# A change to a kernel

A Trainium2 kernel in raw Bass. Each change is traced through the code before it is run; then its result is given, and at the end why.

## The inputs

The reference program's inputs, by name, type and shape:

~~~text
L0_attn_x: float32 [4, 1024, 128]
L0_attn_wq: float32 [128, 128]
L0_attn_wk: float32 [128, 128]
L0_attn_wv: float32 [128, 128]
L0_attn_wo: float32 [128, 128]
L0_attn_bo: float32 [128]
L0_ffn_router_w: float32 [8, 128]
L0_ffn_w1: float32 [8, 256, 128]
L0_ffn_b1: float32 [8, 256]
L0_ffn_w2: float32 [8, 128, 256]
L0_ffn_b2: float32 [8, 128]
~~~

## The kernel

This version passes the check below. Parts that the changes do not touch are left out, as marked.

~~~python
from contextlib import ExitStack
import concourse.bass as bass
from concourse import mybir
P = 128
F32 = mybir.dt.float32
F32R = mybir.dt.float32r
ALU = mybir.AluOpType
ACT = mybir.ActivationFunctionType
AX_X = mybir.AxisListType.X
ds = bass.ds
LN_EPS = 1e-5
DEN_EPS = 1e-6
BELOW_ALL = -3.0e38
def attention_moe_program(nc, x, wqkT, wvT, woT, bo, routerT, w1T, b1T, w2T, b2T, out):
    B, S, D = x.shape
    E = routerT.shape[1]
    F = w1T.shape[1] // E
    FC = F // P
    TPB = S // P
    HALF = TPB // 2
    NH = 16
    DH = D // NH
    HW = HALF * P
    STEPS = 2 * E
    assert D == P and HW == 512 and TPB * E <= P and TPB == 8
    with ExitStack() as ctx:
        def sb(name, shape, dt=F32):
            return ctx.enter_context(nc.sbuf_tensor(name, shape, dt))
        def ps(name, shape):
            return ctx.enter_context(nc.psum_tensor(name, shape, F32))
        def sem(name):
            return ctx.enter_context(nc.semaphore(name))
# ... lines 33 to 38 left out
        w1_lo = sb("w1_lo", [P, E * F], F32R)
        b1_sb = sb("b1_sb", [P, E * FC])
        w2_hi = sb("w2_hi", [P, E * F], F32R)
        w2_lo = sb("w2_lo", [P, E * F], F32R)
        b2_sb = sb("b2_sb", [P, E])
        ident = sb("ident", [P, P])
        ones = sb("ones", [P, P])
        head_mask = sb("head_mask", [P, P])
# ... lines 47 to 88 left out
        combine_all = sb("combine_all", [P, 2, E, HW])
        hidden = sb("hidden", [P, 2, FC, HW])
        hidden_hi = sb("hidden_hi", [P, 2, FC, HW], F32R)
        hidden_lo = sb("hidden_lo", [P, 2, FC, HW], F32R)
        scaled = sb("scaled", [P, 2, HW])
        acc = sb("acc", [P, 2, HW])
        w1_sb = combine_all[:, 0, 0:4, :].rearrange("p e t -> p (e t)")
        w2_sb = combine_all[:, 1, 0:4, :].rearrange("p e t -> p (e t)")
        combine_dram = nc.dram_tensor("combine_dram", [B * TPB * E, P], F32, kind="Internal").ap()
        work = [ps("work0", [P, 512]), ps("work1", [P, 512])]
        small_ps = ps("small_ps", [P, 512])
        h_ps = [[ps(f"h_ps{s}{c}", [P, 512]) for c in range(FC)] for s in range(2)]
        y_ps = ps("y_ps", [P, 512])
# ... lines 102 to 107 left out
        NAMES = """w_attn w1_in w2_in w_small consts zeros w1_split w2_split passed
            parts_done moments_done var_done ln1_rstd_done ln1_mean_done xn1_done bo_added
            xn1T_ps xn1T_done qk_ps exp_done clamped qkf_done k_sum_done knT_sum ksum_ps_done sums_done
            kvT_ps_done kvT_done w_ps_done w_done q_ksum_done den_sum den_done rden_done qs_done qsT_ps qsT_done x1_ps x1_done
            ln2_rstd_done xn2_done xn2T_ps xn2T_done xn2_lo_done
            logit_done route gap_done tanh_done combine_done combT_done combT_copied comb_stored comb_in0 comb_in1
            h_done gelu_done lo_done y_done scaled_done acc_done outT_done out_done out_stored""".split()
        s = {n: sem(n) for n in NAMES}
        x_in = [sem(f"x_in{b}") for b in range(B)]
        def counted(eng, name, n):
            eng.wait_ge(s[name], n + 1)
        def wait_apart(eng, name, value):
            eng.wait_ge(s[name], value)
            eng.sem_inc(s["passed"], 1)
        def token_cols(b, j, n):
            return ds((b * TPB + j) * P, n * P)
        def past_first(b):
            return not isinstance(b, int) or b > 0
        x_dram = x.rearrange("b (p j) d -> b p (j d)", j=TPB)
        out_dram = out.rearrange("b (p j) d -> b p (j d)", j=TPB)
        def spread_combine(sp, b, half):
            src = combine_dram[ds(b * (TPB * E) + half * HALF * E, HALF * E), :]
            src = src.rearrange("(j e) p -> e j p", e=E)
            for e in range(E):
                sp.dma_start(combine_all[:, half, e, :].rearrange("q (j p) -> q j p", p=P),
                             src[e:e + 1].broadcast_to([P, HALF, P])).then_inc(s[f"comb_in{half}"], 16)
        def store_out(sp, b, half):
            counted(sp, "out_done", b * 2 + half + 1)
            if isinstance(b, int):
                dst = out_dram[b][:, half * HALF * D:(half + 1) * HALF * D]
            else:
                dst = out_dram[ds(b, 1)].rearrange("o p n -> (o p) n")[:, half * HALF * D:(half + 1) * HALF * D]
            sp.dma_start(dst, x_sb[:, token_cols(b, half * HALF, HALF)]).then_inc(s["out_stored"], 16)
        def store_combine(sp, b):
            sp.wait_ge(s["combT_copied"], b + 1)
            sp.dma_start(combine_dram[ds(b * (TPB * E), TPB * E), :], combineT[:, :]).then_inc(s["comb_stored"], 16)
            sp.wait_ge(s["comb_stored"], b * 16 + 16)
        def dve_stats(b, tiles):
            for j in tiles:
                last = nc.vector.bn_stats(parts[:, j, :], x_sb[:, token_cols(b, j, 1)])
            if tiles[-1] == TPB - 1:
                last.then_inc(s["parts_done"], 1)
        def dve_moments(dve, use):
            wait_apart(dve, "parts_done", use + 1)
            for j in range(TPB):
                last = nc.vector.bn_aggr(moments[:, j, :], parts[:, j, :])
            last.then_inc(s["moments_done"], 1)
        def pool_rstd(pool, use, rstd, done):
            wait_apart(pool, "moments_done", use + 1)
            nc.gpsimd.tensor_scalar(var_eps[:, :], moments[:, :, 1], LN_EPS, None, ALU.add).then_inc(s["var_done"], 1)
            pool.wait_ge(s["var_done"], use + 1)
            nc.gpsimd.tensor_tensor(rstd, var_eps[:, :], minus_half[:, :], ALU.pow).then_inc(s[done], 1)
        def dve_norm1(dve, b):
            for j in range(TPB):
                t = ds(b * TPB + j, 1)
                last = nc.vector.tensor_scalar(xn1[:, j, :], x_sb[:, token_cols(b, j, 1)], ln1_mean[:, t], ln1_rstd[:, t],
                                               ALU.subtract, ALU.mult)
                if j % HALF == HALF - 1:
                    last.then_inc(s["xn1_done"], 1)
        def dve_norm2(dve, b, half):
            if half == 0:
                dve.wait_ge(s["ln2_rstd_done"], b + 1)
            for j in range(half * HALF, (half + 1) * HALF):
                last = nc.vector.tensor_scalar(xn2[:, j, :], x_sb[:, token_cols(b, j, 1)], moments[:, j, 0:1],
                                               ln2_rstd[:, j:j + 1], ALU.subtract, ALU.mult)
            last.then_inc(s["xn2_done"], 1)
        def pe_transpose_half(dst, src, half):
            for j in range(HALF):
                last = nc.tensor.transpose(dst[:, j * P:(j + 1) * P], src[:, half * HALF + j, :], ident[:, :])
            return last
        def pe_norm1_transposed(pe, b, h):
            pe.wait_ge(s["xn1_done"], b * 2 + h + 1)
            if past_first(b):
                pe.wait_ge(s["xn2_lo_done"], b * 2 - 1 + h)
            pe_transpose_half(work[h], xn1, h).then_inc(s["xn1T_ps"], 1)
        def pe_queries_keys(pe, b, u):
# ... lines 184 to 189 left out
            for i in range(2):
                j = (2 * u + i) % HALF
                last = nc.tensor.matmul(work[u % 2][:, i * 2 * D:(i + 1) * 2 * D], xn1T[:, u // 2, j * P:(j + 1) * P],
                                        wqk_sb[:, :], start=True, stop=True)
            last.then_inc(s["qk_ps"], 1)
        def pe_key_tokens(pe, b, half):
            pe.wait_ge(s["qkf_done"], b * 4 + 2 * half + 2)
            if half == 0 and past_first(b):
                pe.wait_ge(s["combT_copied"], b)
                if not isinstance(b, int):
                    counted(pe, "out_done", b * 2 - 2)
            for j in range(half * HALF, (half + 1) * HALF):
                last = nc.tensor.matmul(knT_ps, xn1[:, j, :], qkf[:, j, 1, :], start=(j == 0), stop=(j == TPB - 1))
            last.then_inc(s["knT_sum"], 1)
        def pe_key_sum(pe, b):
            pe.wait_ge(s["k_sum_done"], b * 4 + 4)
            nc.tensor.matmul(ksum_ps, ones[:, :], k_tiles[:, :], start=True, stop=True).then_inc(s["ksum_ps_done"], 1)
        def pe_kvT(pe, b):
            pe.wait_ge(s["sums_done"], b + 1)
            nc.tensor.matmul(kvT_ps, wv_sb[:, :], sums[:, 0, :], start=True, stop=True).then_inc(s["kvT_ps_done"], 1)
        def pe_w(pe, b):
            pe.wait_ge(s["kvT_done"], b + 1)
            nc.tensor.matmul(w_ps, kvT_heads[:, :], wo_sb[:, :], start=True, stop=True).then_inc(s["w_ps_done"], 1)
        def pe_qs_transposed(pe, b, h):
            pe.wait_ge(s["qs_done"], b * 2 + h + 1)
            pe_transpose_half(work[h], qs, h).then_inc(s["qsT_ps"], 1)
        def pe_project(pe, b, h):
            pe.wait_ge(s["qsT_done"], b * 2 + h + 1)
            if h == 0:
                pe.wait_ge(s["w_done"], b + 1)
            for j in range(HALF):
                last = nc.tensor.matmul(work[h][:, j * P:(j + 1) * P], qsT[:, h, j * P:(j + 1) * P], w_batch[:, :],
                                        start=True, stop=True)
            last.then_inc(s["x1_ps"], 1)
        def pe_norm2_transposed(pe, b, h):
            pe.wait_ge(s["xn2_done"], b * 2 + h + 1)
            pe_transpose_half(work[h], xn2, h).then_inc(s["xn2T_ps"], 1)
        def pe_router(pe, b):
# ... lines 228 to 230 left out
            for t in range(TPB):
                last = nc.tensor.matmul(logit_ps[:, t * E:(t + 1) * E], xn2T[:, t * P:(t + 1) * P], router_sb[:, :],
                                        start=True, stop=True)
            last.then_inc(s["logit_done"], 1)
        def pe_combine_transposed(pe, b):
            wait_apart(pe, "combine_done", b + 1)
            nc.tensor.transpose(combT_ps, combine[:, :, :].rearrange("p j e -> p (j e)"), ident[:, :])\
                .then_inc(s["combT_done"], 1)
        def act_norm1_copy(act, b, h):
            act.wait_ge(s["xn1T_ps"], b * 2 + h + 1)
            nc.scalar.activation(xn1T[:, h, :], work[h][:, :], ACT.Copy).then_inc(s["xn1T_done"], 1)
        def act_exp(act, b, u):
            act.wait_ge(s["qk_ps"], b * 4 + u + 1)
            if u >= 2 or past_first(b):
                act.wait_ge(s["qkf_done"], b * 4 + u - 1)
            nc.scalar.activation(exp_qk[:, u % 2, :], work[u % 2][:, :], ACT.Exp).then_inc(s["exp_done"], 1)
        def act_sums_copy(act, b):
            act.wait_ge(s["ksum_ps_done"], b + 1)
            nc.scalar.activation(sums[:, :, :].rearrange("p a d -> p (a d)"), small_ps[:, 0:2 * D], ACT.Copy)\
                .then_inc(s["sums_done"], 1)
        def act_w_copy(act, b):
            act.wait_ge(s["w_ps_done"], b + 1)
            nc.scalar.activation(w_batch[:, :], w_ps, ACT.Copy).then_inc(s["w_done"], 1)
        def act_qs_copy(act, b, h):
            act.wait_ge(s["qsT_ps"], b * 2 + h + 1)
            nc.scalar.activation(qsT[:, h, :], work[h][:, :], ACT.Copy).then_inc(s["qsT_done"], 1)
        def act_norm2_copies(act, b, h):
            act.wait_ge(s["xn2T_ps"], b * 2 + h + 1)
            nc.scalar.activation(xn2_hi[:, token_cols(b, h * HALF, HALF)], work[h][:, :], ACT.Copy)
            nc.scalar.activation(xn2T[:, h * HW:(h + 1) * HW], work[h][:, :], ACT.Copy).then_inc(s["xn2T_done"], 1)
        def act_tanh(act, b):
            act.wait_ge(s["gap_done"], b + 1)
            nc.scalar.activation(tanh_gap[:, :], gap[:, :], ACT.Tanh, scale=0.5).then_inc(s["tanh_done"], 1)
        def act_combine_copy(act, b):
            act.wait_ge(s["combT_done"], b + 1)
            if past_first(b):
                act.wait_ge(s["comb_stored"], b * 16)
            nc.scalar.activation(combineT[:, :], combT_ps, ACT.Copy).then_inc(s["combT_copied"], 1)
        def pool_key_pairs(pool, b, half):
            pool.wait_ge(s["qkf_done"], b * 4 + 2 * half + 2)
            j = half * HALF
            nc.gpsimd.tensor_tensor(k_pairs[:, half, :, :], qkf[:, j:j + 2, 1, :], qkf[:, j + 2:j + 4, 1, :], ALU.add)\
                .then_inc(s["k_sum_done"], 1)
# ... lines 274 to 280 left out
        def pool_add_bo(pool, b):
            pool.wait_ge(s["xn1_done"], b * 2 + 2)
            cols = x_sb[:, token_cols(b, 0, TPB)].rearrange("p (j d) -> p j d", d=D)
            nc.gpsimd.tensor_tensor(cols, cols, bo_sb[:, :].unsqueeze(1).broadcast_to([P, TPB, D]), ALU.add)\
                .then_inc(s["bo_added"], 1)
        def dve_features(dve, b, u):
            e = exp_qk[:, u % 2, :]
            dve.wait_ge(s["exp_done"], b * 4 + u + 1)
            nc.vector.tensor_scalar(e, e, 1.0, None, ALU.min).then_inc(s["clamped"], 1)
            dve.wait_ge(s["clamped"], b * 4 + u + 1)
            nc.vector.scalar_tensor_tensor(qkf[:, 2 * u:2 * u + 2, :, :].rearrange("p j a d -> p (j a d)"), work[u % 2][:, :],
                                           0.0, e, ALU.max, ALU.add).then_inc(s["qkf_done"], 1)
        def dve_kvT(dve, b):
            dve.wait_ge(s["kvT_ps_done"], b + 1)
            nc.vector.tensor_tensor(kvT_heads[:, :], kvT_ps, head_mask[:, :], ALU.mult).then_inc(s["kvT_done"], 1)
        def dve_den(dve, b, h):
            if h == 0:
                dve.wait_ge(s["sums_done"], b + 1)
            t = slice(h * HALF, (h + 1) * HALF)
            nc.vector.tensor_tensor(q_ksum[:, h, :].rearrange("p (j d) -> p j d", d=D), qkf[:, t, 0, :],
                                    sums[:, 1, :].unsqueeze(1).broadcast_to([P, HALF, D]), ALU.mult).then_inc(s["q_ksum_done"], 1)
            dve.wait_ge(s["q_ksum_done"], b * 2 + h + 1)
            nc.vector.reduce_sum(den[:, h * HALF * NH:(h + 1) * HALF * NH],
                                 q_ksum[:, h, :].rearrange("p (m e) -> p m e", e=DH), AX_X).then_inc(s["den_sum"], 1)
        def dve_rden(dve, b):
            dve.wait_ge(s["den_sum"], b * 2 + 2)
            nc.vector.tensor_scalar(den[:, :], den[:, :], DEN_EPS, None, ALU.add).then_inc(s["den_done"], 1)
            dve.wait_ge(s["den_done"], b + 1)
            nc.vector.reciprocal(rden[:, :], den[:, :]).then_inc(s["rden_done"], 1)
        def dve_qs(dve, b, h):
            if h == 0:
# ... lines 312 to 314 left out
            nc.vector.tensor_tensor(qs[:, t, :].rearrange("p j (n e) -> p j n e", e=DH),
                                    qkf[:, t, 0, :].rearrange("p j (n e) -> p j n e", e=DH),
                                    r.broadcast_to([P, HALF, NH, DH]), ALU.mult).then_inc(s["qs_done"], 1)
        def dve_x1(dve, b, h):
            dve.wait_ge(s["x1_ps"], b * 2 + h + 1)
            if h == 0:
                dve.wait_ge(s["bo_added"], b + 1)
            cols = x_sb[:, token_cols(b, h * HALF, HALF)]
            nc.vector.tensor_tensor(cols, work[h][:, :], cols, ALU.add).then_inc(s["x1_done"], 1)
        def dve_norm2_lo(dve, b, h):
            cols = token_cols(b, h * HALF, HALF)
            dve.wait_ge(s["xn2T_done"], b * 2 + h + 1)
            nc.vector.tensor_tensor(xn2_lo[:, cols], work[h][:, :], xn2_hi[:, cols].bitcast(F32), ALU.subtract)\
                .then_inc(s["xn2_lo_done"], 1)
        ROUTE = 14
        def dve_route(dve, b):
            count = [0]
            def landed(ins):
                count[0] += 1
                ins.then_inc(s["route"], 1)
                dve.wait_ge(s["route"], b * ROUTE + count[0])
            def over_experts(a):
                return a[:, :].unsqueeze(2).broadcast_to([P, TPB, E])
            V = nc.vector
            dve.wait_ge(s["logit_done"], b + 1)
            landed(V.tensor_copy(logits[:, :, :].rearrange("p j e -> p (j e)"), logit_ps))
            def choose(values, top, chosen):
                landed(V.reduce_max(top[:, :], values[:, :, :], AX_X))
                landed(V.tensor_tensor(rt_a[:, :, :], values[:, :, :], over_experts(top), ALU.is_equal))
                landed(V.tensor_tensor(rt_a[:, :, :], rt_a[:, :, :], rank[:, :, :], ALU.mult))
                landed(V.reduce_max(best[:, :], rt_a[:, :, :], AX_X))
                landed(V.tensor_tensor(chosen[:, :, :], rt_a[:, :, :], over_experts(best), ALU.is_equal))
            choose(logits, top1, first)
            landed(V.scalar_tensor_tensor(rt_b[:, :, :], first[:, :, :], BELOW_ALL, logits[:, :, :], ALU.mult, ALU.add))
            choose(rt_b, top2, second)
            V.tensor_tensor(gap[:, :], top1[:, :], top2[:, :], ALU.subtract).then_inc(s["gap_done"], 1)
            dve.wait_ge(s["tanh_done"], b + 1)
            V.tensor_scalar(prob1[:, :], tanh_gap[:, :], 0.5, 0.5, ALU.mult, ALU.add)
            landed(V.tensor_scalar(prob2[:, :], tanh_gap[:, :], -0.5, 0.5, ALU.mult, ALU.add))
            V.tensor_tensor(first[:, :, :], first[:, :, :], over_experts(prob1), ALU.mult)
            landed(V.tensor_tensor(second[:, :, :], second[:, :, :], over_experts(prob2), ALU.mult))
            V.tensor_tensor(combine[:, :, :], first[:, :, :], second[:, :, :], ALU.add).then_inc(s["combine_done"], 1)
            assert count[0] == ROUTE
        def pe_hidden(pe, b, i):
            n = b * STEPS + i
            h, e = divmod(i, E)
            if e == 0:
                pe.wait_ge(s["xn2_lo_done"], b * 2 + h + 1)
            if i >= 2 or past_first(b):
                counted(pe, "gelu_done", (n - 1) * FC)
            cols = token_cols(b, h * HALF, HALF)
            for c in range(FC):
                w = slice((e * FC + c) * P, (e * FC + c + 1) * P)
                dst = h_ps[i % 2][c][:, :]
                nc.tensor.matmul(dst, w1_hi[:, w], xn2_hi[:, cols], start=True, stop=False)
                nc.tensor.matmul(dst, w1_lo[:, w], xn2_hi[:, cols], start=False, stop=False)
                nc.tensor.matmul(dst, w1_hi[:, w], xn2_lo[:, cols], start=False, stop=True).then_inc(s["h_done"], 1)
        def act_gelu(act, b, i):
            n = b * STEPS + i
            if i >= 2 or past_first(b):
                counted(act, "y_done", n - 1)
            for c in range(FC):
                act.wait_ge(s["h_done"], n * FC + c + 1)
                k = (i % E) * FC + c
                for dst in (hidden, hidden_hi):
                    last = nc.scalar.activation(dst[:, i % 2, c, :], h_ps[i % 2][c][:, :], ACT.Gelu, bias=b1_sb[:, k:k + 1])
                last.then_inc(s["gelu_done"], 1)
        def dve_hidden_lo(dve, b, i):
            n = b * STEPS + i
            counted(dve, "gelu_done", (n + 1) * FC)
            lo, hi, all_ = (a[:, i % 2, :, :].rearrange("p c t -> p (c t)") for a in (hidden_lo, hidden_hi, hidden))
            nc.vector.tensor_tensor(lo, all_, hi.bitcast(F32), ALU.subtract).then_inc(s["lo_done"], 1)
        def pe_output(pe, b, i):
            n = b * STEPS + i
            e = i % E
            counted(pe, "scaled_done", n)
            for c in range(FC):
                w = slice((e * FC + c) * P, (e * FC + c + 1) * P)
                nc.tensor.matmul(y_ps[:, :], w2_hi[:, w], hidden_hi[:, i % 2, c, :], start=(c == 0), stop=False)
                nc.tensor.matmul(y_ps[:, :], w2_lo[:, w], hidden_hi[:, i % 2, c, :], start=False, stop=False)
            pe.wait_ge(s["lo_done"], n + 1)
            for c in range(FC):
                w = slice((e * FC + c) * P, (e * FC + c + 1) * P)
                last = nc.tensor.matmul(y_ps[:, :], w2_hi[:, w], hidden_lo[:, i % 2, c, :], start=False, stop=(c == FC - 1))
            last.then_inc(s["y_done"], 1)
        def dve_scale(dve, b, i):
            n = b * STEPS + i
            h, e = divmod(i, E)
            counted(dve, "y_done", n + 1)
            if e == 0:
                dve.wait_ge(s[f"comb_in{h}"], (b + 1) * E * 16)
                counted(dve, "outT_done", b * 2)
            if e in (1, 2) and (h or past_first(b)):
                counted(dve, "acc_done", (b * 2 + h) * (E - 1))
            if e > 2:
                counted(dve, "acc_done", (b * 2 + h) * (E - 1) + e - 2)
            dst = acc[:, h, :] if e == 0 else scaled[:, e % 2, :]
            nc.vector.scalar_tensor_tensor(dst, y_ps[:, :], b2_sb[:, e:e + 1], combine_all[:, h, e, :], ALU.add, ALU.mult)\
                .then_inc(s["scaled_done"], 1)
        def pool_sum(pool, b, i):
            h, e = divmod(i, E)
            if e == 0:
                return
            counted(pool, "scaled_done", b * STEPS + i + 1)
            if e > 1:
                counted(pool, "acc_done", (b * 2 + h) * (E - 1) + e - 1)
            nc.gpsimd.tensor_tensor(acc[:, h, :], acc[:, h, :], scaled[:, e % 2, :], ALU.add).then_inc(s["acc_done"], 1)
        def pe_out_transposed(pe, b, h):
            counted(pe, "acc_done", (b * 2 + h + 1) * (E - 1))
            for j in range(HALF):
                last = nc.tensor.transpose(small_ps[:, j * P:(j + 1) * P], acc[:, h, j * P:(j + 1) * P], ident[:, :])
            last.then_inc(s["outT_done"], 1)
        def dve_out(dve, b, h):
            counted(dve, "outT_done", b * 2 + h + 1)
            cols = x_sb[:, token_cols(b, h * HALF, HALF)]
            nc.vector.tensor_tensor(cols, small_ps[:, :], cols, ALU.add).then_inc(s["out_done"], 1)
        block = ctx.enter_context(nc.Block())
        @block.sync
        def _(sp):
            sp.dma_start(x_sb[:, token_cols(0, 0, TPB)], x_dram[0]).then_inc(x_in[0], 16)
            for dst, src in ((wqk_sb[:, :], wqkT), (wv_sb[:, :], wvT), (wo_sb[:, :], woT), (router_sb[:, :], routerT)):
                sp.dma_start(dst, src).then_inc(s["w_attn"], 16)
            sp.dma_start(w1_sb, w1T).then_inc(s["w1_in"], 16)
            sp.dma_start(x_sb[:, token_cols(1, 0, TPB)], x_dram[1]).then_inc(x_in[1], 16)
            sp.dma_start(w2_sb, w2T).then_inc(s["w2_in"], 16)
            for dst, src in ((bo_sb[:, :], bo.rearrange("(o d) -> o d", o=1).broadcast_to([P, D])), (b1_sb[:, :], b1T),
                             (b2_sb[:, :], b2T)):
                sp.dma_start(dst, src).then_inc(s["w_small"], 16)
            for b in range(2, B):
                sp.dma_start(x_sb[:, token_cols(b, 0, TPB)], x_dram[b]).then_inc(x_in[b], 16)
            store_combine(sp, 0)
            sp.wait_ge(s["w1_split"], 2)
            spread_combine(sp, 0, 0)
            sp.wait_ge(s["w2_split"], 2)
            spread_combine(sp, 0, 1)
            with sp.Fori(1, B) as b:
                store_combine(sp, b)
                for half in range(2):
                    counted(sp, "scaled_done", (b - 1) * STEPS + (half + 1) * E)
                    spread_combine(sp, b, half)
                    store_out(sp, b - 1, half)
            for half in range(2):
                store_out(sp, B - 1, half)
            sp.wait_ge(s["out_stored"], 2 * B * 16)
        @block.gpsimd
        def _(pool):
            g = nc.gpsimd
            pool.sem_inc(s["acc_done"], 1)
            g.memset(ident[:, :], 0.0)
            g.memset(head_mask[:, :], 1.0)
            g.memset(ones[:, :], 1.0)
            for e in range(E):
                g.memset(rank[:, :, e], float(E - e))
            g.memset(minus_half[:, :], -0.5).then_inc(s["zeros"], 1)
            pool.wait_ge(s["zeros"], 1)
            g.affine_select(out=ident[:, :], in_=ident[:, :], compare_op=ALU.not_equal, fill=1.0, base=0,
                            pattern=[[-1, P]], channel_multiplier=1)
            m = head_mask[:, :].rearrange("p (n e) -> p n e", e=DH)
            g.affine_select(out=m, in_=m, compare_op=ALU.is_ge, fill=0.0, base=0,
                            pattern=[[-DH, NH], [0, DH]], channel_multiplier=1).then_inc(s["zeros"], 1)
            pool.wait_ge(s["zeros"], 2)
            g.affine_select(out=m, in_=m, compare_op=ALU.is_ge, fill=0.0, base=DH - 1,
                            pattern=[[DH, NH], [0, DH]], channel_multiplier=-1).then_inc(s["consts"], 1)
            def lower(whole, hi, lo, split):
                pool.wait_ge(s[split], 1)
                g.tensor_tensor(lo[:, :], whole, hi[:, :].bitcast(F32), ALU.subtract).then_inc(s[split], 1)
            def rstd1(b):
                pool_rstd(pool, b, ln1_rstd[:, b * TPB:(b + 1) * TPB], "ln1_rstd_done")
            def experts(b, b_att):
                for i in range(STEPS):
                    if b_att is not None:
                        if i == 1:
                            pool_key_pairs(pool, b_att, 0)
                            pool_key_pairs(pool, b_att, 1)
                            pool_key_sum(pool, b_att)
                        if i == 3:
                            pool_add_bo(pool, b_att)
                        if i == 9:
                            pool_rstd(pool, b_att + B, ln2_rstd[:, :], "ln2_rstd_done")
                    pool_sum(pool, b, i)
            rstd1(0)
            rstd1(1)
            lower(w1_sb, w1_hi, w1_lo, "w1_split")
            pool_key_pairs(pool, 0, 0)
            pool_key_pairs(pool, 0, 1)
            pool_key_sum(pool, 0)
            pool.wait_ge(s["w_small"], 48)
            pool_add_bo(pool, 0)
            rstd1(2)
            rstd1(3)
            pool_rstd(pool, B, ln2_rstd[:, :], "ln2_rstd_done")
            lower(w2_sb, w2_hi, w2_lo, "w2_split")
            with pool.Fori(1, B) as b:
                experts(b - 1, b)
            experts(B - 1, None)
        @block.scalar
        def _(act):
            act.sem_inc(s["gelu_done"], 1)
            def upper(whole, hi, arrived, split):
                act.wait_ge(s[arrived], 16)
                nc.scalar.activation(hi[:, :], whole, ACT.Copy).then_inc(s[split], 1)
            def experts(b, b_att, more):
                for i in range(STEPS):
                    if i + 1 < STEPS:
                        act_gelu(act, b, i + 1)
                    elif more:
                        act_gelu(act, b + 1, 0)
                    if b_att is None:
                        continue
                    for h in range(2):
                        if i == 0:
                            act_norm1_copy(act, b_att, h)
                        if i == 6:
                            act_qs_copy(act, b_att, h)
                        if i == 10:
                            act_norm2_copies(act, b_att, h)
                    if i == 1:
                        for u in range(4):
                            act_exp(act, b_att, u)
                    if i == 3:
                        act_sums_copy(act, b_att)
                    if i == 4:
                        act_w_copy(act, b_att)
                    if i == 12:
                        act_tanh(act, b_att)
                        act_combine_copy(act, b_att)
            upper(w1_sb, w1_hi, "w1_in", "w1_split")
            act_norm1_copy(act, 0, 0)
            act_norm1_copy(act, 0, 1)
            for u in range(4):
                act_exp(act, 0, u)
            upper(w2_sb, w2_hi, "w2_in", "w2_split")
            act_sums_copy(act, 0)
            act_w_copy(act, 0)
            act_qs_copy(act, 0, 0)
            act_qs_copy(act, 0, 1)
            act_norm2_copies(act, 0, 0)
            act_norm2_copies(act, 0, 1)
            act.wait_ge(s["w_small"], 48)
            act_gelu(act, 0, 0)
            act_tanh(act, 0)
            act_combine_copy(act, 0)
            with act.Fori(1, B) as b:
                experts(b - 1, b, True)
            experts(B - 1, None, False)
        @block.vector
        def _(dve):
            dve.sem_inc(s["scaled_done"], 1)
            dve.sem_inc(s["out_done"], 1)
            def stats1(b):
                dve.wait_ge(x_in[b], 16)
                if b > 0:
                    dve.wait_ge(s["moments_done"], b)
                dve_stats(b, range(TPB))
            def moments1(b):
                if b > 0:
                    dve.wait_ge(s["ln1_rstd_done"], b)
                    dve.wait_ge(s["ln1_mean_done"], b)
                dve_moments(dve, b)
                dve.wait_ge(s["moments_done"], b + 1)
                nc.vector.tensor_copy(ln1_mean[:, b * TPB:(b + 1) * TPB], moments[:, :, 0]).then_inc(s["ln1_mean_done"], 1)
            def norm1(b):
                if isinstance(b, int):
                    dve.wait_ge(s["ln1_rstd_done"], b + 1)
                    dve.wait_ge(s["ln1_mean_done"], b + 1)
                else:
                    wait_apart(dve, "knT_sum", b * 2)
                dve_norm1(dve, b)
            def experts(b, b_att, more):
                for i in range(STEPS):
                    if b_att is not None and i == 0:
                        norm1(b_att)
                    if i + 1 < STEPS:
                        dve_hidden_lo(dve, b, i + 1)
                    elif more:
                        dve_hidden_lo(dve, b + 1, 0)
                    dve_scale(dve, b, i)
                    if i == 9:
                        dve_out(dve, b, 0)
                    if b_att is None:
                        continue
                    if i == 1:
                        for u in range(4):
                            dve_features(dve, b_att, u)
                    if i == 3:
                        dve_kvT(dve, b_att)
                        dve_den(dve, b_att, 0)
                    if i == 4:
                        dve_den(dve, b_att, 1)
                        dve_rden(dve, b_att)
                    if i == 5:
                        dve_qs(dve, b_att, 0)
                        dve_qs(dve, b_att, 1)
                    if i == 7:
                        dve_x1(dve, b_att, 0)
                        dve_x1(dve, b_att, 1)
                    if i == 8:
                        wait_apart(dve, "x1_done", b_att * 2 + 2)
                        dve_stats(b_att, range(TPB))
                        dve_moments(dve, b_att + B)
                    if i == 9:
                        dve_norm2(dve, b_att, 0)
                        dve_norm2(dve, b_att, 1)
                    if i == 10:
                        dve_norm2_lo(dve, b_att, 0)
                        dve_norm2_lo(dve, b_att, 1)
                    if i == 11:
                        dve_route(dve, b_att)
                dve_out(dve, b, 1)
            dve.wait_ge(s["consts"], 1)
            stats1(0)
            moments1(0)
# ... lines 627 to 648 left out
            dve_norm2(dve, 0, 1)
            dve_norm2_lo(dve, 0, 0)
            dve_norm2_lo(dve, 0, 1)
            dve_hidden_lo(dve, 0, 0)
            dve_route(dve, 0)
            with dve.Fori(1, B) as b:
                experts(b - 1, b, True)
            experts(B - 1, None, False)
        @block.tensor
        def _(pe):
            pe.sem_inc(s["y_done"], 1)
            pe.sem_inc(s["outT_done"], 1)
            def experts(b, b_att, more):
                for i in range(STEPS):
                    att = b_att is not None
                    if i + 2 < STEPS:
                        pe_hidden(pe, b, i + 2)
                    elif more:
                        pe_hidden(pe, b + 1, i + 2 - STEPS)
                    if att and i == 1:
                        pe_queries_keys(pe, b_att, 0)
                        pe_queries_keys(pe, b_att, 1)
                    if att and i == 2:
                        pe_key_tokens(pe, b_att, 0)
                    if att and i == 3:
                        pe_key_sum(pe, b_att)
                    if i == 9:
                        pe_out_transposed(pe, b, 0)
                    if att and i == 12:
                        pe_combine_transposed(pe, b_att)
                    pe_output(pe, b, i)
                    if not att:
                        continue
                    if i == 1:
                        pe_queries_keys(pe, b_att, 2)
                        pe_queries_keys(pe, b_att, 3)
                    if i == 2:
                        pe_key_tokens(pe, b_att, 1)
                    if i == 3:
                        pe_kvT(pe, b_att)
                    if i == 4:
                        pe_w(pe, b_att)
                    for h in range(2):
                        if i == 0:
                            pe_norm1_transposed(pe, b_att, h)
                        if i == 6:
                            pe_qs_transposed(pe, b_att, h)
                        if i == 7:
                            pe_project(pe, b_att, h)
                        if i == 10:
                            pe_norm2_transposed(pe, b_att, h)
                    if i == 11:
                        pe_router(pe, b_att)
                pe_out_transposed(pe, b, 1)
# ... lines 703 to 725 left out
def kernel(L0_attn_x, L0_attn_wq, L0_attn_wk, L0_attn_wv, L0_attn_wo, L0_attn_bo,
# ... lines 727 to 730 left out
    def c(a):
        return np.ascontiguousarray(a)
    x = np.asarray(L0_attn_x)
    E, F, D = L0_ffn_w1.shape
    FC = F // P
    arrays = {
# ... lines 737 to 742 left out
        "w1T": c(np.asarray(L0_ffn_w1).transpose(2, 0, 1).reshape(D, E * F)),
        "b1T": c(np.asarray(L0_ffn_b1).reshape(E, FC, P).transpose(2, 0, 1).reshape(P, E * FC)),
        "w2T": c(np.asarray(L0_ffn_w2).reshape(E, D, FC, P).transpose(3, 0, 2, 1).reshape(P, E * FC * D)),
        "b2T": c(np.asarray(L0_ffn_b2).T),
    }
    nc = bacc.Bacc("TRN2", target_bir_lowering=False, num_devices=1)
    args = [nc.dram_tensor(f"in_{n}", a.shape, mybir.dt.from_np(a.dtype), kind="ExternalInput").ap()
            for n, a in arrays.items()]
    out = nc.dram_tensor("out", x.shape, F32, kind="ExternalOutput").ap()
# ... lines 752 to 755 left out
~~~

## The check

Each version is built for the chip and then run in the instruction-level simulator with its race detector on. The run must end, and the outputs must be finite and agree with the reference within bounds. A version can fail by a data race, a semaphore race, a deadlock, NaN or inf, wrong values, a read of memory that it has not written, or a refusal by the build. The simulator fills memory that was never written with NaN and refuses most reads of bytes that still belong to an earlier tile. The race detector takes semaphore waits and drains, with what follows from them, as order. Queue order serves between TensorE's matmuls and transposes, except in the row-tile case below; on another engine it does not order a compute instruction's write after an earlier compute instruction's read, whatever the distance. It also counts as data races, when nothing orders them, two engines on one PSUM bank and 32-partition quadrant, reads included; two matmuls from different row tiles of one tiling mode into one bank and quadrant; and two Pool instructions in which different Q7 cores both read or both write the same 16 partitions, the cores being counted from each operand's start partition. A wait on an engine's compute instruction covers its earlier compute instructions. Most reads of SBUF or PSUM bytes last written under another tensor's name are refused, padding included.

## Change 1, to the kernel above

~~~diff
--- before.py
+++ after.py
@@ -11,7 +11,7 @@
 LN_EPS = 1e-5
 DEN_EPS = 1e-6
 BELOW_ALL = -3.0e38
-def attention_moe_program(nc, x, wqkT, wvT, woT, bo, routerT, w1T, b1T, w2T, b2T, out):
+def attention_moe_program(nc, x, wqkT, wvT, woT, bo, routerT, w1T, b1T, w2T, b2, out):
     B, S, D = x.shape
     E = routerT.shape[1]
     F = w1T.shape[1] // E
@@ -40,7 +40,7 @@
         b1_sb = sb("b1_sb", [P, E * FC])
         w2_hi = sb("w2_hi", [P, E * F], F32R)
         w2_lo = sb("w2_lo", [P, E * F], F32R)
-        b2_sb = sb("b2_sb", [P, E])
+        b2_sb = sb("b2_sb", [E, D])
         ident = sb("ident", [P, P])
         ones = sb("ones", [P, P])
         head_mask = sb("head_mask", [P, P])
@@ -90,8 +90,8 @@
         hidden = sb("hidden", [P, 2, FC, HW])
         hidden_hi = sb("hidden_hi", [P, 2, FC, HW], F32R)
         hidden_lo = sb("hidden_lo", [P, 2, FC, HW], F32R)
-        scaled = sb("scaled", [P, 2, HW])
-        acc = sb("acc", [P, 2, HW])
+        combine_rows = sb("combine_rows", [E, 2, HW])
+        y_sb = sb("y_sb", [P, 2, HW])
         w1_sb = combine_all[:, 0, 0:4, :].rearrange("p e t -> p (e t)")
         w2_sb = combine_all[:, 1, 0:4, :].rearrange("p e t -> p (e t)")
         combine_dram = nc.dram_tensor("combine_dram", [B * TPB * E, P], F32, kind="Internal").ap()
@@ -111,7 +111,8 @@
             kvT_ps_done kvT_done w_ps_done w_done q_ksum_done den_sum den_done rden_done qs_done qsT_ps qsT_done x1_ps x1_done
             ln2_rstd_done xn2_done xn2T_ps xn2T_done xn2_lo_done
             logit_done route gap_done tanh_done combine_done combT_done combT_copied comb_stored comb_in0 comb_in1
-            h_done gelu_done lo_done y_done scaled_done acc_done outT_done out_done out_stored""".split()
+            rows_in0 rows_in1
+            h_done gelu_done weighted hi_done lo_done y_done y_copied outT_done out_done out_stored""".split()
         s = {n: sem(n) for n in NAMES}
         x_in = [sem(f"x_in{b}") for b in range(B)]
         def counted(eng, name, n):
@@ -131,6 +132,10 @@
             for e in range(E):
                 sp.dma_start(combine_all[:, half, e, :].rearrange("q (j p) -> q j p", p=P),
                              src[e:e + 1].broadcast_to([P, HALF, P])).then_inc(s[f"comb_in{half}"], 16)
+        def combine_by_expert(sp, b, half):
+            src = combine_dram[ds(b * (TPB * E) + half * HALF * E, HALF * E), :]
+            sp.dma_start(combine_rows[:, half, :].rearrange("e (j p) -> e j p", p=P),
+                         src.rearrange("(j e) p -> e j p", e=E)).then_inc(s[f"rows_in{half}"], 16)
         def store_out(sp, b, half):
             counted(sp, "out_done", b * 2 + half + 1)
             if isinstance(b, int):
@@ -360,10 +365,10 @@
             h, e = divmod(i, E)
             if e == 0:
                 pe.wait_ge(s["xn2_lo_done"], b * 2 + h + 1)
-            if i >= 2 or past_first(b):
-                counted(pe, "gelu_done", (n - 1) * FC)
             cols = token_cols(b, h * HALF, HALF)
             for c in range(FC):
+                if i >= 2 or past_first(b):
+                    counted(pe, "gelu_done", (n - 2) * FC + c + 1)
                 w = slice((e * FC + c) * P, (e * FC + c + 1) * P)
                 dst = h_ps[i % 2][c][:, :]
                 nc.tensor.matmul(dst, w1_hi[:, w], xn2_hi[:, cols], start=True, stop=False)
@@ -371,58 +376,62 @@
                 nc.tensor.matmul(dst, w1_hi[:, w], xn2_lo[:, cols], start=False, stop=True).then_inc(s["h_done"], 1)
         def act_gelu(act, b, i):
             n = b * STEPS + i
+            for c in range(FC):
+                act.wait_ge(s["h_done"], n * FC + c + 1)
+                if i >= 2 or past_first(b):
+                    counted(act, "lo_done", (n - 2) * FC + c + 1)
+                k = (i % E) * FC + c
+                nc.scalar.activation(hidden[:, i % 2, c, :], h_ps[i % 2][c][:, :], ACT.Gelu, bias=b1_sb[:, k:k + 1])\
+                    .then_inc(s["gelu_done"], 1)
+        def dve_weigh(dve, b, i):
+            n = b * STEPS + i
+            h, e = divmod(i, E)
+            if e == 0:
+                dve.wait_ge(s[f"comb_in{h}"], (b + 1) * E * 16)
+            for c in range(FC):
+                counted(dve, "gelu_done", n * FC + c + 1)
+                part = hidden[:, i % 2, c, :]
+                nc.vector.tensor_tensor(part, part, combine_all[:, h, e, :], ALU.mult).then_inc(s["weighted"], 1)
+        def act_hidden_hi(act, b, i):
+            n = b * STEPS + i
             if i >= 2 or past_first(b):
                 counted(act, "y_done", n - 1)
             for c in range(FC):
-                act.wait_ge(s["h_done"], n * FC + c + 1)
-                k = (i % E) * FC + c
-                for dst in (hidden, hidden_hi):
-                    last = nc.scalar.activation(dst[:, i % 2, c, :], h_ps[i % 2][c][:, :], ACT.Gelu, bias=b1_sb[:, k:k + 1])
-                last.then_inc(s["gelu_done"], 1)
-        def dve_hidden_lo(dve, b, i):
+                act.wait_ge(s["weighted"], n * FC + c + 1)
+                nc.scalar.activation(hidden_hi[:, i % 2, c, :], hidden[:, i % 2, c, :], ACT.Copy).then_inc(s["hi_done"], 1)
+        def pool_hidden_lo(pool, b, i):
             n = b * STEPS + i
-            counted(dve, "gelu_done", (n + 1) * FC)
-            lo, hi, all_ = (a[:, i % 2, :, :].rearrange("p c t -> p (c t)") for a in (hidden_lo, hidden_hi, hidden))
-            nc.vector.tensor_tensor(lo, all_, hi.bitcast(F32), ALU.subtract).then_inc(s["lo_done"], 1)
+            for c in range(FC):
+                pool.wait_ge(s["hi_done"], n * FC + c + 1)
+                nc.gpsimd.tensor_tensor(hidden_lo[:, i % 2, c, :], hidden[:, i % 2, c, :],
+                                        hidden_hi[:, i % 2, c, :].bitcast(F32), ALU.subtract).then_inc(s["lo_done"], 1)
         def pe_output(pe, b, i):
             n = b * STEPS + i
-            e = i % E
-            counted(pe, "scaled_done", n)
+            h, e = divmod(i, E)
+            if e == 0:
+                counted(pe, "y_copied", b * 2 + h)
             for c in range(FC):
                 w = slice((e * FC + c) * P, (e * FC + c + 1) * P)
-                nc.tensor.matmul(y_ps[:, :], w2_hi[:, w], hidden_hi[:, i % 2, c, :], start=(c == 0), stop=False)
+                pe.wait_ge(s["hi_done"], n * FC + c + 1)
+                nc.tensor.matmul(y_ps[:, :], w2_hi[:, w], hidden_hi[:, i % 2, c, :], start=(e == 0 and c == 0), stop=False)
                 nc.tensor.matmul(y_ps[:, :], w2_lo[:, w], hidden_hi[:, i % 2, c, :], start=False, stop=False)
-            pe.wait_ge(s["lo_done"], n + 1)
+            if e == E - 1:
+                pe.wait_ge(s[f"rows_in{h}"], (b + 1) * 16)
+                nc.tensor.matmul(y_ps[:, :], b2_sb[:, :], combine_rows[:, h, :], start=False, stop=False)
             for c in range(FC):
                 w = slice((e * FC + c) * P, (e * FC + c + 1) * P)
-                last = nc.tensor.matmul(y_ps[:, :], w2_hi[:, w], hidden_lo[:, i % 2, c, :], start=False, stop=(c == FC - 1))
+                counted(pe, "lo_done", n * FC + c + 1)
+                last = nc.tensor.matmul(y_ps[:, :], w2_hi[:, w], hidden_lo[:, i % 2, c, :], start=False,
+                                        stop=(e == E - 1 and c == FC - 1))
             last.then_inc(s["y_done"], 1)
-        def dve_scale(dve, b, i):
-            n = b * STEPS + i
-            h, e = divmod(i, E)
-            counted(dve, "y_done", n + 1)
-            if e == 0:
-                dve.wait_ge(s[f"comb_in{h}"], (b + 1) * E * 16)
-                counted(dve, "outT_done", b * 2)
-            if e in (1, 2) and (h or past_first(b)):
-                counted(dve, "acc_done", (b * 2 + h) * (E - 1))
-            if e > 2:
-                counted(dve, "acc_done", (b * 2 + h) * (E - 1) + e - 2)
-            dst = acc[:, h, :] if e == 0 else scaled[:, e % 2, :]
-            nc.vector.scalar_tensor_tensor(dst, y_ps[:, :], b2_sb[:, e:e + 1], combine_all[:, h, e, :], ALU.add, ALU.mult)\
-                .then_inc(s["scaled_done"], 1)
-        def pool_sum(pool, b, i):
-            h, e = divmod(i, E)
-            if e == 0:
-                return
-            counted(pool, "scaled_done", b * STEPS + i + 1)
-            if e > 1:
-                counted(pool, "acc_done", (b * 2 + h) * (E - 1) + e - 1)
-            nc.gpsimd.tensor_tensor(acc[:, h, :], acc[:, h, :], scaled[:, e % 2, :], ALU.add).then_inc(s["acc_done"], 1)
+        def dve_y_copy(dve, b, h):
+            counted(dve, "y_done", b * STEPS + (h + 1) * E)
+            counted(dve, "outT_done", b * 2 + h)
+            nc.vector.tensor_copy(y_sb[:, h, :], y_ps[:, :]).then_inc(s["y_copied"], 1)
         def pe_out_transposed(pe, b, h):
-            counted(pe, "acc_done", (b * 2 + h + 1) * (E - 1))
+            counted(pe, "y_copied", b * 2 + h + 1)
             for j in range(HALF):
-                last = nc.tensor.transpose(small_ps[:, j * P:(j + 1) * P], acc[:, h, j * P:(j + 1) * P], ident[:, :])
+                last = nc.tensor.transpose(small_ps[:, j * P:(j + 1) * P], y_sb[:, h, j * P:(j + 1) * P], ident[:, :])
             last.then_inc(s["outT_done"], 1)
         def dve_out(dve, b, h):
             counted(dve, "outT_done", b * 2 + h + 1)
@@ -438,20 +447,24 @@
             sp.dma_start(x_sb[:, token_cols(1, 0, TPB)], x_dram[1]).then_inc(x_in[1], 16)
             sp.dma_start(w2_sb, w2T).then_inc(s["w2_in"], 16)
             for dst, src in ((bo_sb[:, :], bo.rearrange("(o d) -> o d", o=1).broadcast_to([P, D])), (b1_sb[:, :], b1T),
-                             (b2_sb[:, :], b2T)):
+                             (b2_sb[:, :], b2)):
                 sp.dma_start(dst, src).then_inc(s["w_small"], 16)
             for b in range(2, B):
                 sp.dma_start(x_sb[:, token_cols(b, 0, TPB)], x_dram[b]).then_inc(x_in[b], 16)
             store_combine(sp, 0)
             sp.wait_ge(s["w1_split"], 2)
             spread_combine(sp, 0, 0)
+            combine_by_expert(sp, 0, 0)
             sp.wait_ge(s["w2_split"], 2)
             spread_combine(sp, 0, 1)
+            combine_by_expert(sp, 0, 1)
             with sp.Fori(1, B) as b:
                 store_combine(sp, b)
                 for half in range(2):
-                    counted(sp, "scaled_done", (b - 1) * STEPS + (half + 1) * E)
+                    sp.wait_ge(s["weighted"], ((b - 1) * STEPS + (half + 1) * E) * FC)
                     spread_combine(sp, b, half)
+                    counted(sp, "y_done", (b - 1) * STEPS + (half + 1) * E)
+                    combine_by_expert(sp, b, half)
                     store_out(sp, b - 1, half)
             for half in range(2):
                 store_out(sp, B - 1, half)
@@ -459,7 +472,7 @@
         @block.gpsimd
         def _(pool):
             g = nc.gpsimd
-            pool.sem_inc(s["acc_done"], 1)
+            pool.sem_inc(s["lo_done"], 1)
             g.memset(ident[:, :], 0.0)
             g.memset(head_mask[:, :], 1.0)
             g.memset(ones[:, :], 1.0)
@@ -480,7 +493,7 @@
                 g.tensor_tensor(lo[:, :], whole, hi[:, :].bitcast(F32), ALU.subtract).then_inc(s[split], 1)
             def rstd1(b):
                 pool_rstd(pool, b, ln1_rstd[:, b * TPB:(b + 1) * TPB], "ln1_rstd_done")
-            def experts(b, b_att):
+            def experts(b, b_att, more):
                 for i in range(STEPS):
                     if b_att is not None:
                         if i == 1:
@@ -491,7 +504,10 @@
                             pool_add_bo(pool, b_att)
                         if i == 9:
                             pool_rstd(pool, b_att + B, ln2_rstd[:, :], "ln2_rstd_done")
-                    pool_sum(pool, b, i)
+                    if i + 1 < STEPS:
+                        pool_hidden_lo(pool, b, i + 1)
+                    elif more:
+                        pool_hidden_lo(pool, b + 1, 0)
             rstd1(0)
             rstd1(1)
             lower(w1_sb, w1_hi, w1_lo, "w1_split")
@@ -504,9 +520,10 @@
             rstd1(3)
             pool_rstd(pool, B, ln2_rstd[:, :], "ln2_rstd_done")
             lower(w2_sb, w2_hi, w2_lo, "w2_split")
+            pool_hidden_lo(pool, 0, 0)
             with pool.Fori(1, B) as b:
-                experts(b - 1, b)
-            experts(B - 1, None)
+                experts(b - 1, b, True)
+            experts(B - 1, None, False)
         @block.scalar
         def _(act):
             act.sem_inc(s["gelu_done"], 1)
@@ -515,10 +532,11 @@
                 nc.scalar.activation(hi[:, :], whole, ACT.Copy).then_inc(s[split], 1)
             def experts(b, b_att, more):
                 for i in range(STEPS):
-                    if i + 1 < STEPS:
-                        act_gelu(act, b, i + 1)
-                    elif more:
-                        act_gelu(act, b + 1, 0)
+                    for step in (act_gelu, act_hidden_hi):
+                        if i + 1 < STEPS:
+                            step(act, b, i + 1)
+                        elif more:
+                            step(act, b + 1, 0)
                     if b_att is None:
                         continue
                     for h in range(2):
@@ -554,12 +572,13 @@
             act_gelu(act, 0, 0)
             act_tanh(act, 0)
             act_combine_copy(act, 0)
+            act_hidden_hi(act, 0, 0)
             with act.Fori(1, B) as b:
                 experts(b - 1, b, True)
             experts(B - 1, None, False)
         @block.vector
         def _(dve):
-            dve.sem_inc(s["scaled_done"], 1)
+            dve.sem_inc(s["y_copied"], 1)
             dve.sem_inc(s["out_done"], 1)
             def stats1(b):
                 dve.wait_ge(x_in[b], 16)
@@ -584,11 +603,12 @@
                 for i in range(STEPS):
                     if b_att is not None and i == 0:
                         norm1(b_att)
+                    if i == E:
+                        dve_y_copy(dve, b, 0)
                     if i + 1 < STEPS:
-                        dve_hidden_lo(dve, b, i + 1)
+                        dve_weigh(dve, b, i + 1)
                     elif more:
-                        dve_hidden_lo(dve, b + 1, 0)
-                    dve_scale(dve, b, i)
+                        dve_weigh(dve, b + 1, 0)
                     if i == 9:
                         dve_out(dve, b, 0)
                     if b_att is None:
@@ -620,6 +640,7 @@
                         dve_norm2_lo(dve, b_att, 1)
                     if i == 11:
                         dve_route(dve, b_att)
+                dve_y_copy(dve, b, 1)
                 dve_out(dve, b, 1)
             dve.wait_ge(s["consts"], 1)
             stats1(0)
@@ -649,8 +670,8 @@
             dve_norm2(dve, 0, 1)
             dve_norm2_lo(dve, 0, 0)
             dve_norm2_lo(dve, 0, 1)
-            dve_hidden_lo(dve, 0, 0)
             dve_route(dve, 0)
+            dve_weigh(dve, 0, 0)
             with dve.Fori(1, B) as b:
                 experts(b - 1, b, True)
             experts(B - 1, None, False)
@@ -743,7 +764,7 @@
         "w1T": c(np.asarray(L0_ffn_w1).transpose(2, 0, 1).reshape(D, E * F)),
         "b1T": c(np.asarray(L0_ffn_b1).reshape(E, FC, P).transpose(2, 0, 1).reshape(P, E * FC)),
         "w2T": c(np.asarray(L0_ffn_w2).reshape(E, D, FC, P).transpose(3, 0, 2, 1).reshape(P, E * FC * D)),
-        "b2T": c(np.asarray(L0_ffn_b2).T),
+        "b2": c(L0_ffn_b2),
     }
     nc = bacc.Bacc("TRN2", target_bir_lowering=False, num_devices=1)
     args = [nc.dram_tensor(f"in_{n}", a.shape, mybir.dt.from_np(a.dtype), kind="ExternalInput").ap()
~~~

### Trace

1. Hunks in order.
- Signature: `b2T` becomes `b2`; `b2_sb` becomes `[E, D]`.
- `scaled` and `acc` go; `combine_rows [E, 2, HW]` and `y_sb [P, 2, HW]` come.
- Semaphores: `rows_in0/1`, `weighted`, `hi_done`, `y_copied` come; `scaled_done`, `acc_done` go.
- `combine_by_expert`: DMA from `combine_dram` to `combine_rows`.
- `pe_hidden`: `gelu_done` is waited per c. `act_gelu`: writes `hidden` only, waits `lo_done`.
- `dve_weigh`, `act_hidden_hi`, `pool_hidden_lo`: weighting of `hidden` in place, then the high and low parts.
- `pe_output`: accumulates all experts in `y_ps`, plus a bias matmul.
- `dve_y_copy`, `pe_out_transposed`: go through `y_sb`.
- SP waits on `weighted` and `y_done`; seeds move to `lo_done` and `y_copied`.
- Pool, ACT and DVE `experts` and prologues are reordered; the host passes `b2`.

2. Sizes. `w1_sb` takes 4*512 = 2048 columns for E*F, and the spread layout together with `w1_sb` fits E = 8, F = 256, FC = 2, STEPS = 16. Per partition, `scaled` and `acc` free 8 KiB and the two new buffers take 8 KiB; `b2_sb` grows from 32 to 512 bytes. PSUM stays at eight banks. Space growth is small.

3. Is `hidden` reused too early? Gelu n, chunk c waits `counted(act, "lo_done", (n - 2) * FC + c + 1)`. Pool's low part waits `hi_done`, ACT's high part waits `weighted`, so that one count covers the DVE, ACT and Pool accesses of step n-2. With the seed from `pool.sem_inc(s["lo_done"], 1)`, step 2 c 0 waits for 2, which is the first low part. On the first loop trip n = 1 gives 0 and 1, both already met. Closed.

4. Are `hidden_hi` and `hidden_lo` overwritten under a reader? `counted(act, "y_done", n - 1)` waits for n, that is, seed plus outputs 0 to n-2. Output n-2 itself waited every `lo_done` chunk, so Pool's reads are covered as well. Pool's write of `hidden_lo` follows `hi_done` n and so inherits that wait. Closed by `pool.wait_ge(s["hi_done"], n * FC + c + 1)`.

5. `h_ps`: PE step n chunk c waits `(n - 2) * FC + c + 2` on `gelu_done`. Gelu n-2 chunk c is the sole reader now, and brings the seeded count to exactly that. No collision.

6. `y_ps`: start is set only at `e == 0 and c == 0`, the rest accumulate. The Trainium skill's PSUM page says that the first matmul clears the bits of the bank and later ones add. Output 8 waits `y_copied` 2 after the seed, the copy of half 0; that copy waits `y_done` 9, output 7. The bias matmul contracts over 8 rows from partition 0, with fp32 on both operands and [128, 512] out, which is legal; only one small row tile appears. At e = 7 it waits `rows_in` of its half.

7. Who writes the new operands? `combine_rows` is filled by `combine_by_expert` after `store_combine` waited `comb_stored`; reuse waits `y_done` of the old half. `b2_sb` is loaded under `w_small`; ACT waits 48 of it before `act_gelu(act, 0, 0)`, and PE reads it after a chain through `hi_done`. `combine_all` half 0 is rewritten after `weighted` reaches 16 for batch 0, i.e. steps 0 to 7. `y_sb` rewriting waits the transposes through `outT_done`. All ordered.

8. Prologue order. DVE does `dve_route(dve, 0)` and then `dve_weigh(dve, 0, 0)`; ACT does gelu 0, `act_tanh`, `act_combine_copy` and then `act_hidden_hi(act, 0, 0)`. Here tanh comes ahead of the high part, so route gets its tanh, and SP can store and spread the combine. Some DVE and PE prologue lines are left out.

9. Does each engine progress in the loop, trip b = 1 (experts of batch 0, attention of batch 1)? At i = 0 DVE normalises and weighs step 1; ACT does gelu 1, high 1, then the copies. At i = 1 DVE weighs 2 before features, so ACT's high 2 is met and the exps follow. At i = 3 `dve_kvT` needs `act_sums_copy`, which stands after high 4; DVE weighs 4 ahead of `dve_kvT`. At i = 6 the qs copies follow high 7, weighed at DVE's i = 6. At i = 8 `dve_y_copy` needs output 7, which needs high and low 7, already fed. At i = 10 `dve_norm2_lo` needs ACT's copies after high 11; DVE weighs 11 first. These pairs sit at the same i, or DVE's consumer is later, and all close.

10. Is the tanh pair also aligned? It is not: DVE has `if i == 11: dve_route(dve, b_att)`, ACT has `if i == 12: act_tanh(act, b_att)`. At i = 11 DVE weighs step 12, bringing `weighted` to 26, then enters route. Route sets `gap_done` and stops at `dve.wait_ge(s["tanh_done"], b + 1)`, value 2; the prologue's tanh left 1.

11. ACT at i = 12 runs `for step in (act_gelu, act_hidden_hi)` with i + 1 = 13 before the tanh. Gelu 13 can proceed: it needs hidden 13 and low 11. High 13 chunk 0 then waits `act.wait_ge(s["weighted"], n * FC + c + 1)` = 13*2 + 1 = 27. The 27th increment is `dve_weigh` of step 13, which DVE issues at its i = 12, after route returns.

12. Can anything else raise either count? `tanh_done` is raised only by `act_tanh`, and `weighted` only by `dve_weigh`. ACT is held at high 13, DVE inside route. The cycle is route → tanh → high 13 → weigh 13 → route. Before the change ACT at i = 12 ran only gelu 13, which waited on PE counts that did not depend on DVE's step 13, so the one-step offset was harmless.

13. Do the rest stop too? PE's i = 12 waits `combine_done` for batch 1 in `pe_combine_transposed`, which comes at the end of that route. SP waits `combT_copied` 2. Neither can release the cycle; no timing choice avoids it.

14. Weighing: the buffers, counts and PSUM use traced in steps 3 to 7 show no race or unwritten read ahead of the stop. The stop in the first loop trip is certain on every schedule, with ACT waiting for `weighted` 27 and DVE for `tanh_done` 2. The forecast is a deadlock.

Verdict before the run: it deadlocks (chance of passing: 3 in 100).

### Result

The version deadlocked.

~~~text
DeadlockException: Deadlock detected!
simulate(): machine quiescent with 11 timeline(s) still parked — deadlock:
  Core 0: ACT waits for DVE, DVE waits for ACT.
  The program has branches, so an instruction said to be still to come may never run.
  Core 0: ACT is stuck at I-1018 (Activation, kernel.py:401): weighted (Sem158) is 26 and must be >= 27. DVE I-1619 (TensorTensor, kernel.py:394) adds 1 on each pass of its loop, and DVE is stuck in that loop at I-1927; 61 more instructions would add to it.
  Core 0: DVE is stuck at I-1927 (TensorScalarPtr, kernel.py:357): tanh_done (Sem147) is 1 and must be >= 2. ACT I-1022 (Activation, kernel.py:268) would add 1, but comes 2 instructions after I-1018, where ACT is stuck.
  Core 0: SP is stuck at I-3128 (FusedRegOps, just before kernel.py:148): combT_copied (Sem150) is 1 and must be >= 2. ACT I-1027 (Activation, kernel.py:273) would add 1, but comes 4 instructions after I-1018, where ACT is stuck.
  Cor
~~~

## Trying a fix

Steps 10 to 12 found it: `weighted` 26 against 27 is ACT at high 13, and `tanh_done` 1 against 2 is DVE inside `dve_route`. The tanh must precede high 13, so it belongs at ACT's i = 11. SP's `combT_copied` follows; the message is cut afterwards.

~~~diff
--- before.py
+++ after.py
@@ -554,5 +554,5 @@
                     if i == 4:
                         act_w_copy(act, b_att)
-                    if i == 12:
+                    if i == 11:
                         act_tanh(act, b_att)
                         act_combine_copy(act, b_att)
~~~

At i = 11 ACT has finished high 12, weighed by DVE before route, so tanh releases route. The copy then waits for PE's i = 12 transpose, which needs only gelu 12, output 11 and `combine_done`. Counts and space stay. Risk remains in later trips that the stop hid and in left-out lines such as `pe_router`; the recounted `y_copied`, `rows_in` and `lo_done` chains look closed, so passing is likely. Chance of passing: 88 in 100.

The patched version passed the check.

The run confirms the forecast for the simulator; no chip ran the patched version. The patch cures the cycle and keeps the change. It moves `act_combine_copy` too, which the fault did not require: ACT now holds gelu 13 until route and PE's `i` = 12 transpose finish. "Belongs at ACT's i = 11" is too strict: by the code, between gelu 13 and high 13 would also do.

## Why change 1 failed

The rule comes from the code and the message: a queue stopped at a wait cannot reach its later increment. In the kernel before the change, ACT at `i` = 12 ran only `act_gelu` before that tanh, and nothing in that gelu needed DVE's step 13. A chip would hang too, since the Trainium skill's hang page lists unsatisfiable semaphore waits as a cause.

The trace in hindsight. The forecast was right. Steps 10 to 12 decided it and hold. Steps 8 and 9 pass over prologue, `dve_qs` and `pe_queries_keys` lines that are partly left out. The run reached the named waits, so nothing earlier stopped it. The patched version leaves the bias matmul of step 6 and the buffer reuse of steps 3 to 7 unchanged and passes, which bears those steps out for the simulator only.

To carry over. When a change puts a new wait on another engine's count ahead of older work in an in-order queue, check whether that engine waits, directly or through others, for the older work before it raises the count: an offset of one step, harmless before, can close a cycle.
